# A change to a kernel

A Trainium2 kernel in Tile for eight cores. Each change is traced through the code before it is run; then its result is given, and at the end why.

## The inputs

From the reference program:

~~~python
kernel_name = 'mk_adj_resnorm_d4_adj_64_c667c9'
~~~

The reference program's inputs, by name, type and shape, before any split over the cores:

~~~text
x: bfloat16 [8, 2048, 64]
adj: bfloat16 [2048, 2048]
L0_gnn_embedding: bfloat16 [2048, 16]
L0_gnn_weight: bfloat16 [16, 3, 64, 64]
L0_gnn_bias: bfloat16 [16, 64]
L1_gnn_a: bfloat16 [128, 1]
L2_gnn_W: bfloat16 [64, 64]
L2_gnn_b: bfloat16 [64]
L3_gnn_intervention_value: bfloat16 [1, 64]
L3_gnn_W1: bfloat16 [64, 128]
L3_gnn_b1: bfloat16 [64]
L3_gnn_W2: bfloat16 [64, 64]
L3_gnn_b2: bfloat16 [64]
~~~

## The kernel

This version passes the check below.

~~~python
import concourse.bass as bass
from concourse import mybir
BF = mybir.dt.bfloat16
F32 = mybir.dt.float32
ALU = mybir.AluOpType
AF = mybir.ActivationFunctionType
AX = mybir.AxisListType
PSUM = bass.MemoryType.PSUM
GROUP = [list(range(8))]
N, C, T = 2048, 64, 16
EPS = 1e-5
TINY = 2.0 ** -100
def input_shard_spec():
    return {"x": (("core_a", "core_b", "hbm"), None, None)}
def kernel(tc, ins, outs):
    nc = tc.nc
    out = outs[0]
    V, S, P, TE = nc.vector, nc.scalar, nc.gpsimd, nc.tensor
    def mm(o, l, r, start=False, stop=True):
        TE.matmul(o, l, r, start=start, stop=stop, skip_group_check=True)
    c_, p_, w_ = (tc.tile_pool(name="const", bufs=1), tc.tile_pool(name="ps", bufs=1, space=PSUM),
                  tc.tile_pool(name="wk", bufs=1))
    with c_ as c, p_ as psum, w_ as w:
        def ps(tag, name, dt=F32):
            return psum.tile([128, 512 if dt == F32 else 1024], dt, name=name, tag=tag, bufs=2)
        S.preload_act_table_set("natural_log_exp_and_others")
        ident = c.tile([128, 128], BF, name="ident")
        V.memset(ident[:], 0.0)
        P.affine_select(out=ident[:], in_=ident[:], compare_op=ALU.not_equal, fill=1.0, base=0,
                        pattern=[[-1, 128]], channel_multiplier=1)
        AT = c.tile([128, T, N], BF, name="AT")
        xn = c.tile([128, T, C + 1], BF, name="xn", tag="n1")
        embn = c.tile([128, T, 16], BF, name="embn")
        m7 = c.tile([128, 4096], BF, name="m7", tag="M7")
        m6 = c.tile([128, 4096], BF, name="m6", tag="M6")
        w0 = m6[:, 2048:3584].rearrange("p (a b d) -> p a b d", a=8, b=3)
        wv = ins["L0_gnn_weight"].rearrange("(dp d2) k i o -> d2 i dp k o", d2=2)
        def load_AT(g):
            nc.sync.dma_start_transpose(out=AT[:, :, g * 256:(g + 1) * 256], in_=ins["adj"][g * 256:(g + 1) * 256, :])
        nc.sync.dma_start(out=embn[:], in_=ins["L0_gnn_embedding"].rearrange("(p i) d -> p i d", p=128))
        nc.sync.dma_start(out=xn[:, :, 0:C], in_=ins["x"][0].rearrange("(t p) c -> p t c", p=128))
        load_AT(0)
        for d2 in range(2):
            for k in range(3):
                nc.sync.dma_start(out=w0[d2 * 64:(d2 + 1) * 64, :, k, :], in_=wv[d2, :, :, k, :])
        for g in range(1, 8):
            load_AT(g)
        emb2 = m7[:, 2048:3072].rearrange("p (a b d) -> p a b d", a=T, b=2)
        P.memset(emb2, 0.0)
        P.memset(xn[:, :, C:C + 1], 1.0)
        b0 = c.tile([16, C], BF, name="b0")
        P.dma_start(out=b0[:], in_=ins["L0_gnn_bias"][:, :])
        acol = c.tile([64, 2], BF, name="acol")
        P.dma_start(out=acol[:], in_=ins["L1_gnn_a"].rearrange("(two c) one -> c (two one)", two=2))
        W2l = c.tile([64, C], BF, name="W2l")
        P.dma_start(out=W2l[:], in_=ins["L2_gnn_W"][:, :])
        bcol = c.tile([64, 4], BF, name="bcol")
        P.dma_start(out=bcol[:, 0:1], in_=ins["L2_gnn_b"][:].unsqueeze(1))
        P.dma_start(out=bcol[:, 1:2], in_=ins["L3_gnn_b1"][:].unsqueeze(1))
        P.dma_start(out=bcol[:, 2:3], in_=ins["L3_gnn_b2"][:].unsqueeze(1))
        P.dma_start(out=bcol[:, 3:4], in_=ins["L3_gnn_intervention_value"].rearrange("a c -> c a"))
        ivrow = c.tile([1, C], BF, name="ivrow")
        P.dma_start(out=ivrow[:], in_=ins["L3_gnn_intervention_value"][:, :])
        W1n = c.tile([64, 128], BF, name="W1n")
        P.dma_start(out=W1n[:], in_=ins["L3_gnn_W1"][:, :])
        W2n = c.tile([64, C], BF, name="W2n")
        P.dma_start(out=W2n[:], in_=ins["L3_gnn_W2"][:, :])
        sel = m7[0:64, 3072:4096].rearrange("k (a b d) -> k a b d", a=8, b=2)
        for r in range(2):
            V.tensor_copy(sel[32 * r:32 * r + 16].rearrange("k a b c -> k (a b) c"),
                          ident[32 * r:32 * r + 16, 32 * r:32 * r + 16].unsqueeze(2).to_broadcast([16, 16, C]))
        cen = c.tile([64, C], BF, name="cen")
        V.tensor_scalar(out=cen[:], in0=ident[0:64, 0:64], scalar1=1.0 / C, scalar2=None, op0=ALU.subtract)
        idup = c.tile([128, C], BF, name="idup")
        V.tensor_tensor(out=idup[:], in0=ident[:, 0:64], in1=ident[:, 64:128], op=ALU.add)
        zrow = c.tile([1, 512], BF, name="zrow")
        V.memset(zrow[:], 0.0)
        ones = c.tile([128, 128], BF, name="ones")
        V.memset(ones[:], 1.0)
        neg1 = c.tile([128, 1], F32, name="neg1")
        V.memset(neg1[:], -1.0)
        epsc = c.tile([128, 1], F32, name="epsc")
        V.memset(epsc[:], EPS)
        def zero_bank(ap):
            mm(ap, zrow[:, 0:ap.shape[0]], zrow[:, 0:ap.shape[1]], start=True, stop=False)
        for r in range(2):
            V.tensor_copy(emb2[:, :, r, 0:16], embn[:])
        embT = m7[0:64, 0:2048]
        for hh in range(2):
            pt = ps("sm", "eT", BF)
            for i in range(8):
                TE.transpose(pt[0:64, i * 128:(i + 1) * 128], emb2[:, hh * 8 + i].rearrange("p a b -> p (a b)"), ident[:])
            V.tensor_copy(embT.rearrange("k (p i) -> k i p", i=16)[:, hh * 8:(hh + 1) * 8, :],
                          pt[0:64, :].rearrange("k (i p) -> k i p", p=128))
        xd = m6[:, 0:2048].rearrange("p (a b d) -> p a b d", a=T, b=2)
        xT = c.tile([128, N], BF, name="xT", tag="A4")
        for hh in range(2):
            sl = slice(hh * 8, (hh + 1) * 8)
            V.tensor_copy(xd[:, sl], xn[:, sl, 0:C].unsqueeze(2).to_broadcast([128, 8, 2, C]))
        embq = []
        def emb_chunk(q):
            embq.append(w.tile([128, 8, 256], BF, name="embq", tag="eb", bufs=8))
            cols = slice(q * 256, (q + 1) * 256)
            for j in range(2):
                pa, pb = ps("e2", "ebA"), ps("e2", "ebB")
                for i in range(2):
                    for r, pt in enumerate((pa, pb)):
                        dp = 4 * j + 2 * r + i
                        mm(pt[:, i * 256:(i + 1) * 256], sel[32 * r:32 * r + 16, dp].rearrange("k b c -> k (b c)"),
                           embT[32 * r:32 * r + 16, cols], start=True)
                for r, pt in enumerate((pa, pb)):
                    dp = 4 * j + 2 * r
                    S.copy(embq[q][:, dp:dp + 2, :].rearrange("p a b -> p (a b)"), pt[:])
        emb_chunk(0)
        for hh in range(2):
            pt = ps("sm", "xTp", BF)
            for i in range(8):
                TE.transpose(pt[:, i * 128:(i + 1) * 128], xd[:, hh * 8 + i].rearrange("p a b -> p (a b)"), ident[:])
            V.tensor_copy(xT[:, hh * 1024:(hh + 1) * 1024], pt[:])
        emb_chunk(1)
        wc = c.tile([128, 3, 8, C], BF, name="wc")
        for k in (0, 1, 2):
            wf = w.tile([128, 8, C], F32, name="wf", tag="z", bufs=2)
            if k == 0:
                V.tensor_tensor(out=wf[:], in0=w0[:, :, 0, :], in1=w0[:, :, 2, :], op=ALU.subtract)
            else:
                V.tensor_scalar(out=wf[:], in0=w0[:, :, k, :], scalar1=float(k), scalar2=None, op0=ALU.mult)
            wm = w.tile([128, 8], F32, name="wm", tag="ss", bufs=2)
            V.tensor_reduce(out=wm[:], in_=wf[:], op=ALU.add, axis=AX.X)
            V.tensor_scalar(out=wm[:], in0=wm[:], scalar1=1.0 / C, scalar2=None, op0=ALU.mult)
            V.tensor_tensor(out=wc[:, k], in0=wf[:], in1=wm[:].unsqueeze(2).to_broadcast([128, 8, C]), op=ALU.subtract)
        bm = c.tile([16, 1], F32, name="bm")
        V.tensor_reduce(out=bm[:], in_=b0[:], op=ALU.add, axis=AX.X)
        V.tensor_scalar(out=bm[:], in0=bm[:], scalar1=1.0 / C, scalar2=None, op0=ALU.mult)
        b0c = c.tile([16, C], BF, name="b0c")
        V.tensor_scalar(out=b0c[:], in0=b0[:], scalar1=bm[:], scalar2=None, op0=ALU.subtract)
        def small(name, lhsT, rhs, rows=128):
            pt = ps("sm", name)
            mm(pt[0:rows, 0:rhs.shape[1]], lhsT, rhs, start=True)
            sb = c.tile([rows, rhs.shape[1]], BF, name=name + "s")
            V.tensor_copy(sb[:], pt[0:rows, 0:rhs.shape[1]])
            return sb
        def dupcols(name, src):
            t = c.tile([64, 2, C], BF, name=name)
            V.tensor_copy(t[:], src.unsqueeze(1).to_broadcast([64, 2, C]))
            return t[:].rearrange("k a b -> k (a b)")
        def small_matrices():
            W2ld = dupcols("W2ld", W2l[:])
            W2nd = dupcols("W2nd", W2n[:])
            bb = c.tile([64, 2, 128], BF, name="bb")
            V.tensor_copy(bb[:, 0, :], bcol[:, 0:1].to_broadcast([64, 128]))
            V.tensor_copy(bb[:, 1, :], bcol[:, 2:3].to_broadcast([64, 128]))
            L2W = small("L2W", W2ld, cen[:])
            L2b = small("L2b", bb[:, 0, :], cen[:])
            L3W2 = small("L3W2", W2nd, cen[:])
            L3b2 = small("L3b2", bb[:, 1, :], cen[:])
            W1T = []
            for k in range(2):
                pt = ps("sm", "w1t", BF)
                for h in range(2):
                    TE.transpose(pt[h * 64:(h + 1) * 64, 0:64], W1n[:, k * 64:(k + 1) * 64], ident[0:64, 0:64])
                sb = c.tile([128, C], BF, name=f"W1T{k}")
                V.tensor_copy(sb[:], pt[:, 0:64])
                W1T.append(sb)
            Um = small("Um", W2nd, W1T[0][0:64, :])
            Vm = small("Vm", W2nd, W1T[1][0:64, :])
            gb = small("gb", bb[:, 1, :], W1T[1][0:64, :])
            b1c = c.tile([128, 2], F32, name="b1c")
            w1ad = dupcols("w1ad", W1T[0][0:64, :])
            iddup = dupcols("iddup", ident[0:64, 0:64])
            pt = ps("sm", "b1p")
            mm(pt[:, 0:1], iddup, bcol[:, 1:2], start=True)
            mm(pt[:, 1:2], iddup, bcol[:, 1:2], start=True, stop=False)
            mm(pt[:, 1:2], w1ad, bcol[:, 2:3])
            V.tensor_copy(b1c[:], pt[:, 0:2])
            a1b = c.tile([64, 128], BF, name="a1b")
            V.tensor_copy(a1b[:], acol[:, 0:1].to_broadcast([64, 128]))
            return L2W, L2b, L3W2, L3b2, W1T, Um, Vm, gb, b1c, a1b
        R0 = [ps("r", "R0") for _ in range(2)]
        T2 = [ps("t2", "T2") for _ in range(2)]
        for t_ in R0 + T2:
            zero_bank(t_[:])
        def r_slot(t):
            return R0[t // 8][:, (t % 8) * 64:(t % 8 + 1) * 64]
        def z_chunk(k, src, q, eng, tag):
            z = w.tile([128, 8, 256], BF, name="z" + tag, tag=tag, bufs=2)
            eng.tensor_tensor(out=z[:], in0=embq[q][:], in1=src.unsqueeze(1).to_broadcast([128, 8, 256]), op=ALU.mult)
            for i in range(2):
                for dp in range(8):
                    mm(r_slot(q * 2 + i), z[:, dp, i * 128:(i + 1) * 128], wc[:, k, dp, :])
        for t in range(T):
            mm(r_slot(t), xT[0:64, t * 128:(t + 1) * 128], cen[:])
            mm(r_slot(t), embT[0:16, t * 128:(t + 1) * 128], b0c[:])
        MT = []
        T1 = c.tile([128, T, 2, C], BF, name="T1d", tag="T1d")
        rsum = c.tile([128, T], F32, name="rsum")
        def t2_pair(p, m):
            for h in range(2):
                q = 2 * p + h
                mm(T2[p // 2][h * 64:(h + 1) * 64, (p % 2) * 256:(p % 2 + 1) * 256], T1[:, m, 0, :],
                   AT[:, m, q * 256:(q + 1) * 256])
        def z0(q, eng):
            z_chunk(0, xT[:, q * 256:(q + 1) * 256], q, eng, "z0" if eng is P else "z")
        for q in range(8):
            pt = ps("sm", "t1p")
            for i in range(2):
                t = 2 * q + i
                for m in range(T):
                    mm(pt[:, i * 65:(i + 1) * 65], AT[:, m, t * 128:(t + 1) * 128], xn[:, m, :],
                       start=(m == 0), stop=(m == T - 1))
            pv = pt[:, 0:130].rearrange("p (a b) -> p a b", b=65)
            S.copy(T1[:, 2 * q:2 * q + 2], pv[:, :, 0:C].unsqueeze(2).to_broadcast([128, 2, 2, C]))
            V.tensor_copy(rsum[:, 2 * q:2 * q + 2].unsqueeze(2), pv[:, :, C:C + 1])
            if q < 6:
                emb_chunk(q + 2)
            t1T = w.tile([128, 256], BF, name="t1T", tag="tt", bufs=4)
            pt = ps("sm", "t1Tp", BF)
            for i in range(2):
                TE.transpose(pt[:, i * 128:(i + 1) * 128], T1[:, 2 * q + i].rearrange("p a b -> p (a b)"), ident[:])
            V.tensor_copy(t1T[:], pt[:, 0:256])
            if q % 2:
                p = q // 2
                for m in range(4 * p):
                    t2_pair(p, m)
                for pp_ in range(p + 1):
                    for m in range(4 * p, 4 * p + 4):
                        t2_pair(pp_, m)
            z_chunk(1, t1T[:], q, V, "z")
            z0(q, V if q in (0, 1) else P)
            MT.append(c.tile([128, T, 256], BF, name="MT", tag=f"M{q}"))
            V.tensor_scalar(out=MT[q][:], in0=AT[:, :, q * 256:(q + 1) * 256],
                            scalar1=0.5, scalar2=None, op0=ALU.is_gt)
            if q == 1:
                L2W, L2b, L3W2, L3b2, W1T, Um, Vm, gb, b1c, a1b = small_matrices()
        def rstd(cen_sq, n, name):
            ss = w.tile([128, 8], F32, name=name + "s", tag="ss", bufs=2)
            V.tensor_reduce(out=ss[:, 0:n], in_=cen_sq, op=ALU.add, axis=AX.X)
            rs = w.tile([128, 8], F32, name=name + "r", tag="rs", bufs=2)
            S.activation(rs[:, 0:n], ss[:, 0:n], AF.Ln, scale=1.0 / C, bias=epsc[:])
            S.activation(rs[:, 0:n], rs[:, 0:n], AF.Exp, scale=-0.5)
            return rs[:, 0:n].unsqueeze(2).to_broadcast([128, n, C])
        def ln(dst, r, name):
            sq = w.tile([128, 4, C], F32, name=name + "q", tag="f", bufs=4)
            S.activation(sq[:].rearrange("p a b -> p (a b)"), r, AF.Square)
            V.tensor_tensor(out=dst, in0=r.rearrange("p (a b) -> p a b", b=C), in1=rstd(sq[:], 4, name), op=ALU.mult)
        h1 = c.tile([128, T, C], BF, name="h1")
        G = c.tile([128, N], BF, name="G", tag="A4")
        H = c.tile([128, T], F32, name="H")
        E2 = c.tile([128, T], F32, name="E2")
        Eh = c.tile([128, T, C + 1], BF, name="Eh", tag="n1")
        for p in range(4):
            for h in range(2):
                t2T = w.tile([128, 256], BF, name="t2T", tag="tt", bufs=4)
                src = T2[p // 2][h * 64:(h + 1) * 64, (p % 2) * 256:(p % 2 + 1) * 256]
                S.copy(t2T[0:64, :], src)
                S.copy(t2T[64:128, :], src)
                q = 2 * p + h
                z_chunk(2, t2T[:], q, P if q in (1, 4) else V, "z0" if q in (1, 4) else "z")
            sl, cs = slice(4 * p, 4 * p + 4), slice(p * 512, (p + 1) * 512)
            ln(h1[:, sl], R0[p // 2][:, (p % 2) * 256:(p % 2 + 1) * 256], "l0")
            h1T = w.tile([64, 512], BF, name="h1T", tag="h1T", bufs=2)
            pt = ps("sm", "h1Tp", BF)
            for i in range(4):
                TE.transpose(pt[0:64, i * 128:(i + 1) * 128], h1[:, 4 * p + i, :], ident[:])
            S.copy(h1T[:], pt[0:64, 0:512])
            pt = ps("sm", "s1p")
            mm(pt[:], a1b[:], h1T[:], start=True)
            S.activation(G[:, cs], pt[:], AF.Exp, scale=-0.8)
            s2 = ps("sm", "s2p")
            for i in range(4):
                t = 4 * p + i
                mm(s2[:, i:i + 1], h1T[:, i * 128:(i + 1) * 128], acol[:, 1:2], start=True)
            S.activation(H[:, sl], s2[:, 0:4], AF.Exp, scale=-0.8)
            S.activation(E2[:, sl], s2[:, 0:4], AF.Exp)
            P.tensor_tensor(out=Eh[:, sl, 0:C], in0=h1[:, sl], in1=E2[:, sl].unsqueeze(2).to_broadcast([128, 4, C]), op=ALU.mult)
            P.tensor_copy(Eh[:, sl, C:C + 1], E2[:, sl].unsqueeze(2))
        hsd = c.tile([1, 4, C + 1], BF, name="hsd")
        V.memset(hsd[:], N * TINY)
        POOL_U = ({1, 4}, {1, 4})
        ACT_U = ({0, 2, 3, 5, 6}, {0, 2, 3, 6})
        def l1_post(o, q):
            sl = slice(4 * q, 4 * q + 4)
            o = o[:, 0:260].rearrange("p (a b) -> p a b", b=C + 1)
            bc = lambda a: a.unsqueeze(2).to_broadcast([128, 4, C])
            rd = w.tile([128, 4], F32, name="rd", tag="rd", bufs=2)
            V.reciprocal(out=rd[:], in_=o[:, :, C])
            u = w.tile([128, 4, C], F32, name="u", tag="f", bufs=4)
            V.tensor_tensor(out=u[:], in0=o[:, :, 0:C], in1=bc(rd[:]), op=ALU.mult)
            e = w.tile([128, 4, C], F32, name="e", tag="f", bufs=4)
            S.activation(e[:], u[:], AF.Exp)
            V.scalar_tensor_tensor(out=e[:], in0=e[:], scalar=1.0, in1=h1[:, sl, :], op0=ALU.min, op1=ALU.add)
            V.scalar_tensor_tensor(out=u[:], in0=u[:], scalar=0.0, in1=e[:], op0=ALU.max, op1=ALU.add)
            mu = w.tile([128, 4], F32, name="mu", tag="mu", bufs=2)
            V.tensor_reduce(out=mu[:], in_=u[:], op=ALU.add, axis=AX.X)
            V.tensor_scalar(out=mu[:], in0=mu[:], scalar1=1.0 / C, scalar2=None, op0=ALU.mult)
            V.tensor_tensor(out=u[:], in0=u[:], in1=bc(mu[:]), op=ALU.subtract)
            S.activation(e[:], u[:], AF.Square)
            V.tensor_tensor(out=h2[:, sl, :], in0=u[:], in1=rstd(e[:], 4, "l1"), op=ALU.mult)
            P.tensor_tensor(out=h2b[:, sl, :], in0=h2[:, sl, :], in1=L2b[:].unsqueeze(1).to_broadcast([128, 4, C]), op=ALU.add)
        for hf in range(2):
            O = [ps("e2" if hf else "t2", "O") for _ in range(2)]
            for o in O:
                zero_bank(o[:, 0:260])
            for jp in range(8):
                act, eng = jp in ACT_U[hf], (P if jp in POOL_U[hf] else V)
                pm = w.tile([128, 2, 1024], BF, name="pm", tag="eb", bufs=8)
                pp = w.tile([128, 2, 1024], BF, name="pp", tag="z0" if jp % 2 else "z", bufs=2)
                g = G[:, hf * 1024:(hf + 1) * 1024]
                for jj in range(2):
                    j = 2 * jp + jj
                    if act:
                        S.activation(pm[:, jj, :], g, AF.Relu, scale=H[:, j:j + 1], bias=neg1[:])
                    else:
                        V.tensor_scalar(out=pm[:, jj, :], in0=g, scalar1=H[:, j:j + 1], scalar2=1.0, op0=ALU.mult, op1=ALU.max)
                for q in range(4):
                    eng.tensor_tensor(out=pp[:, :, q * 256:(q + 1) * 256], in0=pm[:, :, q * 256:(q + 1) * 256],
                                      in1=MT[hf * 4 + q][:, 2 * jp:2 * jp + 2, :], op=ALU.mult)
                for jj in range(2):
                    j = 2 * jp + jj
                    for t in range(8):
                        slot = O[t // 4][:, (t % 4) * 65:(t % 4 + 1) * 65]
                        if act:
                            mm(slot, MT[hf * 4 + t // 2][:, j, (t % 2) * 128:(t % 2 + 1) * 128], Eh[:, j, :])
                        mm(slot, pp[:, jj, t * 128:(t + 1) * 128], Eh[:, j, :])
            if hf == 0:
                hs = ps("sm", "hs")
                for t in range(T):
                    mm(hs[0:1, 0:C], ones[:, 0:1], h1[:, t, :], start=(t == 0), stop=(t == T - 1))
                S.activation(hsd[:, :, 0:C], hs[0:1, 0:C].unsqueeze(1).to_broadcast([1, 4, C]), AF.Copy, scale=TINY)
            for i in range(2):
                mm(O[i][:, 0:260], ones[0:1, :], hsd[:].rearrange("k a b -> k (a b)"))
            if hf == 0:
                m0 = c.tile([128, 2, T, C], BF, name="m0", tag="M0")
                h2, h2b = m0[:, 0], m0[:, 1]
            for i in range(2):
                l1_post(O[i], hf * 2 + i)
        rdeg = c.tile([128, T], F32, name="rdeg")
        V.tensor_scalar(out=rdeg[:], in0=rsum[:], scalar1=1.0, scalar2=None, op0=ALU.add)
        V.reciprocal(out=rdeg[:], in_=rdeg[:])
        rdb = c.tile([128, 1024], BF, name="rdb", tag="T1d")
        for b in range(2):
            pt = ps("sm", "rdp")
            for t in range(8 * b, 8 * b + 8):
                h, i = (t // 4) % 2, t % 4
                dg = w.tile([128, 128], BF, name="dg", tag="dg", bufs=2)
                P.tensor_scalar(out=dg[:], in0=ident[:], scalar1=rdeg[:, t:t + 1], scalar2=1.0, op0=ALU.mult, op1=ALU.mult)
                mm(pt[h * 64:(h + 1) * 64, i * 128:(i + 1) * 128], ones[:, 0:64], dg[:], start=True)
            S.copy(rdb[:, b * 512:(b + 1) * 512], pt[:])
        def apply_A(acc, src, ms, b, start=False):
            for m in ms:
                for h in range(2):
                    q = 2 * b + h
                    mm(acc[b][h * 64:(h + 1) * 64, :], src[m], AT[:, m, q * 512:(q + 1) * 512], start=(start and m == ms[0]))
        LO, HI = list(range(8)), list(range(8, 16))
        acc = [ps("r", "l2a") for _ in range(2)]
        h2l = [h2[:, m, :] for m in range(T)]
        def add_self(b):
            for i in range(4):
                for h in range(2):
                    mm(acc[b][h * 64:(h + 1) * 64, i * 128:(i + 1) * 128], h2[:, 8 * b + 4 * h + i, :], ident[:])
        apply_A(acc, h2l, LO, 0, True)
        apply_A(acc, h2l, LO, 1, True)
        add_self(0)
        m1 = c.tile([128, 4, 1024], BF, name="m1", tag="M1")
        agT, h3T, v0T = m1[:, 0], m1[:, 1], m1[:, 2]
        h3 = m1[:, 3].rearrange("p (a b) -> p a b", b=C)
        v00 = c.tile([128, C], BF, name="v00")
        for b in range(2):
            apply_A(acc, h2l, HI, b)
            if b:
                add_self(1)
            cs = slice(b * 512, (b + 1) * 512)
            for hc in range(2):
                ch = slice(b * 512 + hc * 256, b * 512 + (hc + 1) * 256)
                V.tensor_tensor(out=agT[:, ch], in0=acc[b][:, hc * 256:(hc + 1) * 256], in1=rdb[:, ch], op=ALU.mult)
            tp = ps("e2", "h3Tp", BF)
            for h in range(2):
                q = 2 * b + h
                rq = ps("sm", "rq")
                mm(rq[:, 0:256], ident[:], h2b[:, 4 * q:4 * q + 4, :].rearrange("p a b -> p (a b)"), start=True, stop=False)
                for i in range(4):
                    mm(rq[:, i * 64:(i + 1) * 64], agT[h * 64:(h + 1) * 64, b * 512 + i * 128:b * 512 + (i + 1) * 128],
                       L2W[h * 64:(h + 1) * 64, :])
                ln(h3[:, 4 * q:4 * q + 4, :], rq[:, 0:256], "l2")
                for i in range(4):
                    TE.transpose(tp[h * 64:(h + 1) * 64, i * 128:(i + 1) * 128], h3[:, 4 * q + i, :], ident[:])
                if q == 0:
                    P.tensor_copy(v00[:], h3[:, 0, :])
                    P.tensor_copy(v00[0:1, :], ivrow[:])
            S.copy(h3T[:, cs], tp[:, 0:512])
            P.tensor_copy(v0T[:, cs], h3T[:, cs])
            if b == 0:
                P.tensor_copy(v0T[0:64, 0:1], bcol[:, 3:4])
        pk = c.tile([128, 4, 1024], BF, name="pk", tag="M2")
        eT, hT = pk[:, 0, :], pk[:, 1, :]
        acc = [ps("t2", "ea") for _ in range(2)]
        v0l = [v00[:]] + [h3[:, m, :] for m in range(1, T)]
        apply_A(acc, v0l, LO, 0, True)
        apply_A(acc, v0l, LO, 1, True)
        def g_half(g, hT, b):
            for h in range(2):
                q = 2 * b + h
                gp = ps("sm", "gp")
                for i in range(4):
                    mm(gp[:, i * 64:(i + 1) * 64], hT[h * 64:(h + 1) * 64, b * 512 + i * 128:b * 512 + (i + 1) * 128],
                       Vm[h * 64:(h + 1) * 64, :], start=True)
                V.tensor_tensor(out=g[:, q * 4:(q + 1) * 4, :], in0=gp[:, 0:256].rearrange("p (a b) -> p a b", b=C),
                                in1=gb[:].unsqueeze(1).to_broadcast([128, 4, C]), op=ALU.add)
        m3 = c.tile([128, 4, 1024], BF, name="m3", tag="M3")
        g = m3[:, 0].rearrange("p (a b) -> p a b", b=C)
        for b in range(2):
            cs = slice(b * 512, (b + 1) * 512)
            apply_A(acc, v0l, HI, b)
            S.copy(eT[:, cs], acc[b][:])
            pre = ps("r", "pre1")
            for h in range(2):
                hs_ = slice(h * 64, (h + 1) * 64)
                mm(pre[hs_, :], W1T[0][hs_, :], v0T[hs_, cs], start=True, stop=False)
                mm(pre[hs_, :], W1T[1][hs_, :], eT[hs_, cs])
            S.activation(hT[:, cs], pre[:], AF.Relu, bias=b1c[:, 0:1])
            g_half(g, hT, b)
        for step in range(2):
            acc = [ps("e2" if step else "r", "sa") for _ in range(2)]
            hTn = pk[:, 2 + step, :]
            gl = [g[:, m, :] for m in range(T)]
            gn = m3[:, 1].rearrange("p (a b) -> p a b", b=C) if step == 0 else None
            for b in range(2):
                cs = slice(b * 512, (b + 1) * 512)
                for h in range(2):
                    hs_ = slice(h * 64, (h + 1) * 64)
                    mm(acc[b][hs_, :], Um[hs_, :], hT[hs_, cs], start=True, stop=False)
            apply_A(acc, gl, LO, 0)
            apply_A(acc, gl, LO, 1)
            for b in range(2):
                cs = slice(b * 512, (b + 1) * 512)
                apply_A(acc, gl, HI, b)
                S.activation(hTn[:, cs], acc[b][:], AF.Relu, bias=b1c[:, 1:2])
                if gn is not None:
                    g_half(gn, hTn, b)
            hT, g = hTn, gn
        for b in range(2):
            y = m3[:, 2 + b, 0:512].rearrange("p (q i c) -> p q i c", q=2, i=4)
            every = c.tile([128, 8, 512], BF, name="every", tag=f"M{4 + b}")
            for h in range(2):
                hs_ = slice(h * 64, (h + 1) * 64)
                rq = ps("sm", "rqf")
                mm(rq[:, 0:256], ident[:], L3b2[:].unsqueeze(1).to_broadcast([128, 4, C]), start=True, stop=False)
                for i in range(4):
                    cols = slice(b * 512 + i, (b + 1) * 512, 4)
                    o = rq[:, i * 64:(i + 1) * 64]
                    mm(o, h3T[hs_, cols], idup[hs_, :])
                    mm(o, hT[hs_, cols], L3W2[hs_, :])
                ln(y[:, h], rq[:, 0:256], "lf")
            with tc.collective(replica_groups=GROUP, shared_outs=[every[:]], sems=1) as cc:
                (recv,) = cc.sems
                inc = cc.remote_dma_broadcast_einops(every[:], y.rearrange("p q i c -> p (q i c)"), remote_sem=recv,
                                                     repeat="R p f -> S p R f")
                cc.wait_inc(recv, inc, acquire=[every[:]])
            for bt in range(8):
                nc.sync.dma_start(
                    out=out[bt, b * 1024:(b + 1) * 1024, :].rearrange("(q p i) c -> p q (i c)", q=2, p=128),
                    in_=every[:, bt, :].rearrange("p (q f) -> p q f", q=2))
~~~

## The check

Each version is built for the chip and then run in the instruction-level simulator with its race detector on. The run must end, and the outputs must be finite and agree with the reference within bounds. A version can fail by a data race, a semaphore race, a deadlock, NaN or inf, wrong values, a read of memory that it has not written, or a refusal by the build. The simulator fills memory that was never written with NaN and refuses most reads of bytes that still belong to an earlier tile. Tile gives a tile its slot at its first write; tiles of one tag take their slots in the order in which the code first writes them, while other ready work may be reordered; a deadlock over slots is found when the kernel is built.

## Change 1, to the kernel above

~~~diff
--- before.py
+++ after.py
@@ -23,31 +23,34 @@
     with c_ as c, p_ as psum, w_ as w:
         def ps(tag, name, dt=F32):
             return psum.tile([128, 512 if dt == F32 else 1024], dt, name=name, tag=tag, bufs=2)
+        AT = c.tile([128, T, N], BF, name="AT")
+        xn = c.tile([128, T, C + 1], BF, name="xn", tag="n1")
+        embn = c.tile([128, T, 16], BF, name="embn")
+        mc = c.tile([128, 8192], BF, name="mc", tag="MC")
+        embT = mc[0:64, 0:2048]
+        emb2 = mc[:, 2048:3072].rearrange("p (a b d) -> p a b d", a=T, b=2)
+        sel = mc[0:64, 3072:4096].rearrange("k (a b d) -> k a b d", a=8, b=2)
+        xd = mc[:, 4096:6144].rearrange("p (a b d) -> p a b d", a=T, b=2)
+        w0 = mc[:, 6144:7680].rearrange("p (a b d) -> p a b d", a=8, b=3)
+        wv = ins["L0_gnn_weight"].rearrange("(dp d2) k i o -> d2 i dp k o", d2=2)
+        order = tc.manual_schedule()
+        order.__enter__()
+        def load_AT(g):
+            nc.sync.dma_start_transpose(out=AT[:, :, g * 256:(g + 1) * 256], in_=ins["adj"][g * 256:(g + 1) * 256, :])
+        nc.sync.dma_start(out=embn[:], in_=ins["L0_gnn_embedding"].rearrange("(p i) d -> p i d", p=128))
+        nc.sync.dma_start(out=xn[:, :, 0:C], in_=ins["x"][0].rearrange("(t p) c -> p t c", p=128))
+        load_AT(0)
+        for k in (1, 0, 2):
+            for d2 in range(2):
+                nc.sync.dma_start(out=w0[d2 * 64:(d2 + 1) * 64, :, k, :], in_=wv[d2, :, :, k, :])
+        for g in range(1, 8):
+            load_AT(g)
         S.preload_act_table_set("natural_log_exp_and_others")
         ident = c.tile([128, 128], BF, name="ident")
         V.memset(ident[:], 0.0)
         P.affine_select(out=ident[:], in_=ident[:], compare_op=ALU.not_equal, fill=1.0, base=0,
                         pattern=[[-1, 128]], channel_multiplier=1)
-        AT = c.tile([128, T, N], BF, name="AT")
-        xn = c.tile([128, T, C + 1], BF, name="xn", tag="n1")
-        embn = c.tile([128, T, 16], BF, name="embn")
-        m7 = c.tile([128, 4096], BF, name="m7", tag="M7")
-        m6 = c.tile([128, 4096], BF, name="m6", tag="M6")
-        w0 = m6[:, 2048:3584].rearrange("p (a b d) -> p a b d", a=8, b=3)
-        wv = ins["L0_gnn_weight"].rearrange("(dp d2) k i o -> d2 i dp k o", d2=2)
-        def load_AT(g):
-            nc.sync.dma_start_transpose(out=AT[:, :, g * 256:(g + 1) * 256], in_=ins["adj"][g * 256:(g + 1) * 256, :])
-        nc.sync.dma_start(out=embn[:], in_=ins["L0_gnn_embedding"].rearrange("(p i) d -> p i d", p=128))
-        nc.sync.dma_start(out=xn[:, :, 0:C], in_=ins["x"][0].rearrange("(t p) c -> p t c", p=128))
-        load_AT(0)
-        for d2 in range(2):
-            for k in range(3):
-                nc.sync.dma_start(out=w0[d2 * 64:(d2 + 1) * 64, :, k, :], in_=wv[d2, :, :, k, :])
-        for g in range(1, 8):
-            load_AT(g)
-        emb2 = m7[:, 2048:3072].rearrange("p (a b d) -> p a b d", a=T, b=2)
-        P.memset(emb2, 0.0)
-        P.memset(xn[:, :, C:C + 1], 1.0)
+        V.memset(emb2, 0.0)
         b0 = c.tile([16, C], BF, name="b0")
         P.dma_start(out=b0[:], in_=ins["L0_gnn_bias"][:, :])
         acol = c.tile([64, 2], BF, name="acol")
@@ -65,14 +68,6 @@
         P.dma_start(out=W1n[:], in_=ins["L3_gnn_W1"][:, :])
         W2n = c.tile([64, C], BF, name="W2n")
         P.dma_start(out=W2n[:], in_=ins["L3_gnn_W2"][:, :])
-        sel = m7[0:64, 3072:4096].rearrange("k (a b d) -> k a b d", a=8, b=2)
-        for r in range(2):
-            V.tensor_copy(sel[32 * r:32 * r + 16].rearrange("k a b c -> k (a b) c"),
-                          ident[32 * r:32 * r + 16, 32 * r:32 * r + 16].unsqueeze(2).to_broadcast([16, 16, C]))
-        cen = c.tile([64, C], BF, name="cen")
-        V.tensor_scalar(out=cen[:], in0=ident[0:64, 0:64], scalar1=1.0 / C, scalar2=None, op0=ALU.subtract)
-        idup = c.tile([128, C], BF, name="idup")
-        V.tensor_tensor(out=idup[:], in0=ident[:, 0:64], in1=ident[:, 64:128], op=ALU.add)
         zrow = c.tile([1, 512], BF, name="zrow")
         V.memset(zrow[:], 0.0)
         ones = c.tile([128, 128], BF, name="ones")
@@ -81,22 +76,32 @@
         V.memset(neg1[:], -1.0)
         epsc = c.tile([128, 1], F32, name="epsc")
         V.memset(epsc[:], EPS)
+        hsd = c.tile([1, 4, C + 1], BF, name="hsd")
+        V.memset(hsd[:], N * TINY)
+        cen = c.tile([64, C], BF, name="cen")
+        V.tensor_scalar(out=cen[:], in0=ident[0:64, 0:64], scalar1=1.0 / C, scalar2=None, op0=ALU.subtract)
         def zero_bank(ap):
             mm(ap, zrow[:, 0:ap.shape[0]], zrow[:, 0:ap.shape[1]], start=True, stop=False)
+        R0 = [ps("r", "R0") for _ in range(2)]
+        T2 = [ps("t2", "T2") for _ in range(2)]
+        for t_ in R0 + T2:
+            zero_bank(t_[:])
         for r in range(2):
             V.tensor_copy(emb2[:, :, r, 0:16], embn[:])
-        embT = m7[0:64, 0:2048]
+        for r in range(2):
+            V.tensor_copy(sel[32 * r:32 * r + 16].rearrange("k a b c -> k (a b) c"),
+                          ident[32 * r:32 * r + 16, 32 * r:32 * r + 16].unsqueeze(2).to_broadcast([16, 16, C]))
         for hh in range(2):
             pt = ps("sm", "eT", BF)
             for i in range(8):
                 TE.transpose(pt[0:64, i * 128:(i + 1) * 128], emb2[:, hh * 8 + i].rearrange("p a b -> p (a b)"), ident[:])
-            V.tensor_copy(embT.rearrange("k (p i) -> k i p", i=16)[:, hh * 8:(hh + 1) * 8, :],
-                          pt[0:64, :].rearrange("k (i p) -> k i p", p=128))
-        xd = m6[:, 0:2048].rearrange("p (a b d) -> p a b d", a=T, b=2)
+            (S.copy if hh else V.tensor_copy)(embT.rearrange("k (p i) -> k i p", i=16)[:, hh * 8:(hh + 1) * 8, :],
+                                              pt[0:64, :].rearrange("k (i p) -> k i p", p=128))
         xT = c.tile([128, N], BF, name="xT", tag="A4")
         for hh in range(2):
             sl = slice(hh * 8, (hh + 1) * 8)
             V.tensor_copy(xd[:, sl], xn[:, sl, 0:C].unsqueeze(2).to_broadcast([128, 8, 2, C]))
+        V.memset(xn[:, :, C:C + 1], 1.0)
         embq = []
         def emb_chunk(q):
             embq.append(w.tile([128, 8, 256], BF, name="embq", tag="eb", bufs=8))
@@ -119,7 +124,7 @@
             V.tensor_copy(xT[:, hh * 1024:(hh + 1) * 1024], pt[:])
         emb_chunk(1)
         wc = c.tile([128, 3, 8, C], BF, name="wc")
-        for k in (0, 1, 2):
+        def weights(k):
             wf = w.tile([128, 8, C], F32, name="wf", tag="z", bufs=2)
             if k == 0:
                 V.tensor_tensor(out=wf[:], in0=w0[:, :, 0, :], in1=w0[:, :, 2, :], op=ALU.subtract)
@@ -129,78 +134,85 @@
             V.tensor_reduce(out=wm[:], in_=wf[:], op=ALU.add, axis=AX.X)
             V.tensor_scalar(out=wm[:], in0=wm[:], scalar1=1.0 / C, scalar2=None, op0=ALU.mult)
             V.tensor_tensor(out=wc[:, k], in0=wf[:], in1=wm[:].unsqueeze(2).to_broadcast([128, 8, C]), op=ALU.subtract)
+        def r_slot(t):
+            return R0[t // 8][:, (t % 8) * 64:(t % 8 + 1) * 64]
+        def z_mul(src, q, eng):
+            tag = "z0" if eng is P else "z"
+            z = w.tile([128, 8, 256], BF, name="z" + tag, tag=tag, bufs=2)
+            eng.tensor_tensor(out=z[:], in0=embq[q][:], in1=src.unsqueeze(1).to_broadcast([128, 8, 256]), op=ALU.mult)
+            return z
+        def z_mm(z, k, q):
+            for i in range(2):
+                for dp in range(8):
+                    mm(r_slot(q * 2 + i), z[:, dp, i * 128:(i + 1) * 128], wc[:, k, dp, :])
+        def z0(q, eng):
+            return z_mul(xT[:, q * 256:(q + 1) * 256], q, eng)
+        T1 = c.tile([128, T, 2, C], BF, name="T1d", tag="T1d")
+        rsum = c.tile([128, T], F32, name="rsum")
+        MT = [c.tile([128, T, 1024], BF, name="MA", tag="MA"), c.tile([128, T, 512], BF, name="MB", tag="MB"), None]
+        def mask(q):
+            lo = q * 256
+            if q == 6:
+                MT[2] = c.tile([128, T, 512], BF, name="MCm", tag="MC")
+            dst = MT[0][:, :, lo:lo + 256] if q < 4 else MT[q // 2 - 1][:, :, (q % 2) * 256:(q % 2 + 1) * 256]
+            V.tensor_scalar(out=dst, in0=AT[:, :, lo:lo + 256], scalar1=0.5, scalar2=None, op0=ALU.is_gt)
+        def t2_pair(p, m):
+            for h in range(2):
+                q = 2 * p + h
+                mm(T2[p // 2][h * 64:(h + 1) * 64, (p % 2) * 256:(p % 2 + 1) * 256], T1[:, m, 0, :],
+                   AT[:, m, q * 256:(q + 1) * 256])
+        def dupcols(name, src):
+            t = c.tile([64, 2, C], BF, name=name)
+            V.tensor_copy(t[:], src.unsqueeze(1).to_broadcast([64, 2, C]))
+            return t[:].rearrange("k a b -> k (a b)")
+        sm = {}
+        def small_a():
+            W2ld = dupcols("W2ld", W2l[:])
+            sm["W2nd"] = dupcols("W2nd", W2n[:])
+            bb = c.tile([64, 2, 128], BF, name="bb")
+            V.tensor_copy(bb[:, 0, :], bcol[:, 0:1].to_broadcast([64, 128]))
+            V.tensor_copy(bb[:, 1, :], bcol[:, 2:3].to_broadcast([64, 128]))
+            sm["bb"] = bb
+            sm["iddup"] = dupcols("iddup", ident[0:64, 0:64])
+            sm["a1b"] = c.tile([64, 128], BF, name="a1b")
+            V.tensor_copy(sm["a1b"][:], acol[:, 0:1].to_broadcast([64, 128]))
+            sm["idup"] = c.tile([128, C], BF, name="idup")
+            V.tensor_tensor(out=sm["idup"][:], in0=ident[:, 0:64], in1=ident[:, 64:128], op=ALU.add)
+            pt = ps("sm", "sa")
+            for i, l in enumerate((W2ld, bb[:, 0, :], sm["W2nd"], bb[:, 1, :])):
+                mm(pt[:, i * 64:(i + 1) * 64], l, cen[:], start=True)
+            sa = c.tile([128, 4, C], BF, name="sma")
+            V.tensor_copy(sa[:].rearrange("p a b -> p (a b)"), pt[:, 0:256])
+            sm["a"] = sa
+            pt = ps("sm", "w1t", BF)
+            for k in range(2):
+                for h in range(2):
+                    TE.transpose(pt[h * 64:(h + 1) * 64, k * 64:(k + 1) * 64], W1n[:, k * 64:(k + 1) * 64], ident[0:64, 0:64])
+            sm["W1T"] = c.tile([128, 2, C], BF, name="W1T")
+            V.tensor_copy(sm["W1T"][:].rearrange("p a b -> p (a b)"), pt[:, 0:128])
+            sm["w1ad"] = dupcols("w1ad", sm["W1T"][0:64, 0, :])
+        def small_b():
+            W1T, bb, W2nd = sm["W1T"], sm["bb"], sm["W2nd"]
+            pt = ps("sm", "sb")
+            mm(pt[:, 0:128], W2nd, W1T[0:64].rearrange("p a b -> p (a b)"), start=True)
+            mm(pt[:, 128:192], bb[:, 1, :], W1T[0:64, 1, :], start=True)
+            mm(pt[:, 192:193], sm["iddup"], bcol[:, 1:2], start=True)
+            mm(pt[:, 193:194], sm["iddup"], bcol[:, 1:2], start=True, stop=False)
+            mm(pt[:, 193:194], sm["w1ad"], bcol[:, 2:3])
+            sb = c.tile([128, 3, C], BF, name="smb")
+            V.tensor_copy(sb[:].rearrange("p a b -> p (a b)"), pt[:, 0:192])
+            sm["b"] = sb
+            sm["b1c"] = c.tile([128, 2], F32, name="b1c")
+            V.tensor_copy(sm["b1c"][:], pt[:, 192:194])
         bm = c.tile([16, 1], F32, name="bm")
         V.tensor_reduce(out=bm[:], in_=b0[:], op=ALU.add, axis=AX.X)
         V.tensor_scalar(out=bm[:], in0=bm[:], scalar1=1.0 / C, scalar2=None, op0=ALU.mult)
         b0c = c.tile([16, C], BF, name="b0c")
         V.tensor_scalar(out=b0c[:], in0=b0[:], scalar1=bm[:], scalar2=None, op0=ALU.subtract)
-        def small(name, lhsT, rhs, rows=128):
-            pt = ps("sm", name)
-            mm(pt[0:rows, 0:rhs.shape[1]], lhsT, rhs, start=True)
-            sb = c.tile([rows, rhs.shape[1]], BF, name=name + "s")
-            V.tensor_copy(sb[:], pt[0:rows, 0:rhs.shape[1]])
-            return sb
-        def dupcols(name, src):
-            t = c.tile([64, 2, C], BF, name=name)
-            V.tensor_copy(t[:], src.unsqueeze(1).to_broadcast([64, 2, C]))
-            return t[:].rearrange("k a b -> k (a b)")
-        def small_matrices():
-            W2ld = dupcols("W2ld", W2l[:])
-            W2nd = dupcols("W2nd", W2n[:])
-            bb = c.tile([64, 2, 128], BF, name="bb")
-            V.tensor_copy(bb[:, 0, :], bcol[:, 0:1].to_broadcast([64, 128]))
-            V.tensor_copy(bb[:, 1, :], bcol[:, 2:3].to_broadcast([64, 128]))
-            L2W = small("L2W", W2ld, cen[:])
-            L2b = small("L2b", bb[:, 0, :], cen[:])
-            L3W2 = small("L3W2", W2nd, cen[:])
-            L3b2 = small("L3b2", bb[:, 1, :], cen[:])
-            W1T = []
-            for k in range(2):
-                pt = ps("sm", "w1t", BF)
-                for h in range(2):
-                    TE.transpose(pt[h * 64:(h + 1) * 64, 0:64], W1n[:, k * 64:(k + 1) * 64], ident[0:64, 0:64])
-                sb = c.tile([128, C], BF, name=f"W1T{k}")
-                V.tensor_copy(sb[:], pt[:, 0:64])
-                W1T.append(sb)
-            Um = small("Um", W2nd, W1T[0][0:64, :])
-            Vm = small("Vm", W2nd, W1T[1][0:64, :])
-            gb = small("gb", bb[:, 1, :], W1T[1][0:64, :])
-            b1c = c.tile([128, 2], F32, name="b1c")
-            w1ad = dupcols("w1ad", W1T[0][0:64, :])
-            iddup = dupcols("iddup", ident[0:64, 0:64])
-            pt = ps("sm", "b1p")
-            mm(pt[:, 0:1], iddup, bcol[:, 1:2], start=True)
-            mm(pt[:, 1:2], iddup, bcol[:, 1:2], start=True, stop=False)
-            mm(pt[:, 1:2], w1ad, bcol[:, 2:3])
-            V.tensor_copy(b1c[:], pt[:, 0:2])
-            a1b = c.tile([64, 128], BF, name="a1b")
-            V.tensor_copy(a1b[:], acol[:, 0:1].to_broadcast([64, 128]))
-            return L2W, L2b, L3W2, L3b2, W1T, Um, Vm, gb, b1c, a1b
-        R0 = [ps("r", "R0") for _ in range(2)]
-        T2 = [ps("t2", "T2") for _ in range(2)]
-        for t_ in R0 + T2:
-            zero_bank(t_[:])
-        def r_slot(t):
-            return R0[t // 8][:, (t % 8) * 64:(t % 8 + 1) * 64]
-        def z_chunk(k, src, q, eng, tag):
-            z = w.tile([128, 8, 256], BF, name="z" + tag, tag=tag, bufs=2)
-            eng.tensor_tensor(out=z[:], in0=embq[q][:], in1=src.unsqueeze(1).to_broadcast([128, 8, 256]), op=ALU.mult)
-            for i in range(2):
-                for dp in range(8):
-                    mm(r_slot(q * 2 + i), z[:, dp, i * 128:(i + 1) * 128], wc[:, k, dp, :])
-        for t in range(T):
-            mm(r_slot(t), xT[0:64, t * 128:(t + 1) * 128], cen[:])
-            mm(r_slot(t), embT[0:16, t * 128:(t + 1) * 128], b0c[:])
-        MT = []
-        T1 = c.tile([128, T, 2, C], BF, name="T1d", tag="T1d")
-        rsum = c.tile([128, T], F32, name="rsum")
-        def t2_pair(p, m):
-            for h in range(2):
-                q = 2 * p + h
-                mm(T2[p // 2][h * 64:(h + 1) * 64, (p % 2) * 256:(p % 2 + 1) * 256], T1[:, m, 0, :],
-                   AT[:, m, q * 256:(q + 1) * 256])
-        def z0(q, eng):
-            z_chunk(0, xT[:, q * 256:(q + 1) * 256], q, eng, "z0" if eng is P else "z")
+        weights(1)
+        weights(0)
+        zz = {0: z0(0, V)}
+        pend = []
         for q in range(8):
             pt = ps("sm", "t1p")
             for i in range(2):
@@ -211,27 +223,51 @@
             pv = pt[:, 0:130].rearrange("p (a b) -> p a b", b=65)
             S.copy(T1[:, 2 * q:2 * q + 2], pv[:, :, 0:C].unsqueeze(2).to_broadcast([128, 2, 2, C]))
             V.tensor_copy(rsum[:, 2 * q:2 * q + 2].unsqueeze(2), pv[:, :, C:C + 1])
-            if q < 6:
-                emb_chunk(q + 2)
+            p = q // 2
+            if q % 2:
+                for m in range(4 * p):
+                    t2_pair(p, m)
+            for a_ in pend:
+                z_mm(*a_)
+            pend = []
+            if q == 0:
+                for t in range(T):
+                    mm(r_slot(t), xT[0:64, t * 128:(t + 1) * 128], cen[:])
+                    mm(r_slot(t), embT[0:16, t * 128:(t + 1) * 128], b0c[:])
             t1T = w.tile([128, 256], BF, name="t1T", tag="tt", bufs=4)
             pt = ps("sm", "t1Tp", BF)
             for i in range(2):
                 TE.transpose(pt[:, i * 128:(i + 1) * 128], T1[:, 2 * q + i].rearrange("p a b -> p (a b)"), ident[:])
             V.tensor_copy(t1T[:], pt[:, 0:256])
             if q % 2:
-                p = q // 2
-                for m in range(4 * p):
-                    t2_pair(p, m)
                 for pp_ in range(p + 1):
                     for m in range(4 * p, 4 * p + 4):
                         t2_pair(pp_, m)
-            z_chunk(1, t1T[:], q, V, "z")
-            z0(q, V if q in (0, 1) else P)
-            MT.append(c.tile([128, T, 256], BF, name="MT", tag=f"M{q}"))
-            V.tensor_scalar(out=MT[q][:], in0=AT[:, :, q * 256:(q + 1) * 256],
-                            scalar1=0.5, scalar2=None, op0=ALU.is_gt)
+            if q < 6:
+                emb_chunk(q + 2)
+                zz[q + 2] = z0(q + 2, P)
+            if q == 2:
+                weights(2)
+            z = z_mul(t1T[:], q, V)
+            pend.append((z, 1, q))
+            if q == 0:
+                pend.append((zz[0], 0, 0))
             if q == 1:
-                L2W, L2b, L3W2, L3b2, W1T, Um, Vm, gb, b1c, a1b = small_matrices()
+                pend.append((z0(1, V), 0, 1))
+            if 2 <= q < 6:
+                pend.append((zz[q], 0, q))
+            if q == 3:
+                small_a()
+            if q == 4:
+                small_b()
+            if q == 1:
+                mask(0)
+            if q >= 1:
+                mask(q)
+        L2W, L2b, L3W2, L3b2 = (sm["a"][:, i, :] for i in range(4))
+        W1T = [sm["W1T"][:, k, :] for k in range(2)]
+        Um, Vm, gb = (sm["b"][:, i, :] for i in range(3))
+        b1c, a1b, idup = sm["b1c"], sm["a1b"], sm["idup"]
         def rstd(cen_sq, n, name):
             ss = w.tile([128, 8], F32, name=name + "s", tag="ss", bufs=2)
             V.tensor_reduce(out=ss[:, 0:n], in_=cen_sq, op=ALU.add, axis=AX.X)
@@ -248,6 +284,9 @@
         H = c.tile([128, T], F32, name="H")
         E2 = c.tile([128, T], F32, name="E2")
         Eh = c.tile([128, T, C + 1], BF, name="Eh", tag="n1")
+        order.__exit__(None, None, None)
+        for a_ in pend + [(zz[6], 0, 6), (zz[7], 0, 7)]:
+            z_mm(*a_)
         for p in range(4):
             for h in range(2):
                 t2T = w.tile([128, 256], BF, name="t2T", tag="tt", bufs=4)
@@ -255,7 +294,7 @@
                 S.copy(t2T[0:64, :], src)
                 S.copy(t2T[64:128, :], src)
                 q = 2 * p + h
-                z_chunk(2, t2T[:], q, P if q in (1, 4) else V, "z0" if q in (1, 4) else "z")
+                z_mm(z_mul(t2T[:], q, P if q == 3 else V), 2, q)
             sl, cs = slice(4 * p, 4 * p + 4), slice(p * 512, (p + 1) * 512)
             ln(h1[:, sl], R0[p // 2][:, (p % 2) * 256:(p % 2 + 1) * 256], "l0")
             h1T = w.tile([64, 512], BF, name="h1T", tag="h1T", bufs=2)
@@ -274,8 +313,6 @@
             S.activation(E2[:, sl], s2[:, 0:4], AF.Exp)
             P.tensor_tensor(out=Eh[:, sl, 0:C], in0=h1[:, sl], in1=E2[:, sl].unsqueeze(2).to_broadcast([128, 4, C]), op=ALU.mult)
             P.tensor_copy(Eh[:, sl, C:C + 1], E2[:, sl].unsqueeze(2))
-        hsd = c.tile([1, 4, C + 1], BF, name="hsd")
-        V.memset(hsd[:], N * TINY)
         POOL_U = ({1, 4}, {1, 4})
         ACT_U = ({0, 2, 3, 5, 6}, {0, 2, 3, 6})
         def l1_post(o, q):
@@ -296,7 +333,7 @@
             V.tensor_tensor(out=u[:], in0=u[:], in1=bc(mu[:]), op=ALU.subtract)
             S.activation(e[:], u[:], AF.Square)
             V.tensor_tensor(out=h2[:, sl, :], in0=u[:], in1=rstd(e[:], 4, "l1"), op=ALU.mult)
-            P.tensor_tensor(out=h2b[:, sl, :], in0=h2[:, sl, :], in1=L2b[:].unsqueeze(1).to_broadcast([128, 4, C]), op=ALU.add)
+            P.tensor_tensor(out=h2b[:, sl, :], in0=h2[:, sl, :], in1=L2b.unsqueeze(1).to_broadcast([128, 4, C]), op=ALU.add)
         for hf in range(2):
             O = [ps("e2" if hf else "t2", "O") for _ in range(2)]
             for o in O:
@@ -312,15 +349,15 @@
                         S.activation(pm[:, jj, :], g, AF.Relu, scale=H[:, j:j + 1], bias=neg1[:])
                     else:
                         V.tensor_scalar(out=pm[:, jj, :], in0=g, scalar1=H[:, j:j + 1], scalar2=1.0, op0=ALU.mult, op1=ALU.max)
-                for q in range(4):
-                    eng.tensor_tensor(out=pp[:, :, q * 256:(q + 1) * 256], in0=pm[:, :, q * 256:(q + 1) * 256],
-                                      in1=MT[hf * 4 + q][:, 2 * jp:2 * jp + 2, :], op=ALU.mult)
+                for M, lo, hi in ([(MT[0], 0, 1024)], [(MT[1], 0, 512), (MT[2], 512, 1024)])[hf]:
+                    eng.tensor_tensor(out=pp[:, :, lo:hi], in0=pm[:, :, lo:hi], in1=M[:, 2 * jp:2 * jp + 2, :], op=ALU.mult)
                 for jj in range(2):
                     j = 2 * jp + jj
                     for t in range(8):
                         slot = O[t // 4][:, (t % 4) * 65:(t % 4 + 1) * 65]
                         if act:
-                            mm(slot, MT[hf * 4 + t // 2][:, j, (t % 2) * 128:(t % 2 + 1) * 128], Eh[:, j, :])
+                            M = MT[0][:, j, t * 128:(t + 1) * 128] if hf == 0 else MT[1 + t // 4][:, j, (t % 4) * 128:(t % 4 + 1) * 128]
+                            mm(slot, M, Eh[:, j, :])
                         mm(slot, pp[:, jj, t * 128:(t + 1) * 128], Eh[:, j, :])
             if hf == 0:
                 hs = ps("sm", "hs")
@@ -330,8 +367,8 @@
             for i in range(2):
                 mm(O[i][:, 0:260], ones[0:1, :], hsd[:].rearrange("k a b -> k (a b)"))
             if hf == 0:
-                m0 = c.tile([128, 2, T, C], BF, name="m0", tag="M0")
-                h2, h2b = m0[:, 0], m0[:, 1]
+                late = c.tile([128, 14, T, C], BF, name="late", tag="MA")
+                h2, h2b = late[:, 0], late[:, 1]
             for i in range(2):
                 l1_post(O[i], hf * 2 + i)
         rdeg = c.tile([128, T], F32, name="rdeg")
@@ -361,9 +398,9 @@
         apply_A(acc, h2l, LO, 0, True)
         apply_A(acc, h2l, LO, 1, True)
         add_self(0)
-        m1 = c.tile([128, 4, 1024], BF, name="m1", tag="M1")
-        agT, h3T, v0T = m1[:, 0], m1[:, 1], m1[:, 2]
-        h3 = m1[:, 3].rearrange("p (a b) -> p a b", b=C)
+        flat = lambda k: late[:, k].rearrange("p a b -> p (a b)")
+        agT, h3T, v0T = flat(2), flat(3), flat(4)
+        h3 = late[:, 5]
         v00 = c.tile([128, C], BF, name="v00")
         for b in range(2):
             apply_A(acc, h2l, HI, b)
@@ -391,8 +428,7 @@
             P.tensor_copy(v0T[:, cs], h3T[:, cs])
             if b == 0:
                 P.tensor_copy(v0T[0:64, 0:1], bcol[:, 3:4])
-        pk = c.tile([128, 4, 1024], BF, name="pk", tag="M2")
-        eT, hT = pk[:, 0, :], pk[:, 1, :]
+        eT, hT = flat(6), flat(7)
         acc = [ps("t2", "ea") for _ in range(2)]
         v0l = [v00[:]] + [h3[:, m, :] for m in range(1, T)]
         apply_A(acc, v0l, LO, 0, True)
@@ -405,9 +441,8 @@
                     mm(gp[:, i * 64:(i + 1) * 64], hT[h * 64:(h + 1) * 64, b * 512 + i * 128:b * 512 + (i + 1) * 128],
                        Vm[h * 64:(h + 1) * 64, :], start=True)
                 V.tensor_tensor(out=g[:, q * 4:(q + 1) * 4, :], in0=gp[:, 0:256].rearrange("p (a b) -> p a b", b=C),
-                                in1=gb[:].unsqueeze(1).to_broadcast([128, 4, C]), op=ALU.add)
-        m3 = c.tile([128, 4, 1024], BF, name="m3", tag="M3")
-        g = m3[:, 0].rearrange("p (a b) -> p a b", b=C)
+                                in1=gb.unsqueeze(1).to_broadcast([128, 4, C]), op=ALU.add)
+        g = late[:, 10]
         for b in range(2):
             cs = slice(b * 512, (b + 1) * 512)
             apply_A(acc, v0l, HI, b)
@@ -421,9 +456,9 @@
             g_half(g, hT, b)
         for step in range(2):
             acc = [ps("e2" if step else "r", "sa") for _ in range(2)]
-            hTn = pk[:, 2 + step, :]
+            hTn = flat(8 + step)
             gl = [g[:, m, :] for m in range(T)]
-            gn = m3[:, 1].rearrange("p (a b) -> p a b", b=C) if step == 0 else None
+            gn = late[:, 11] if step == 0 else None
             for b in range(2):
                 cs = slice(b * 512, (b + 1) * 512)
                 for h in range(2):
@@ -439,12 +474,12 @@
                     g_half(gn, hTn, b)
             hT, g = hTn, gn
         for b in range(2):
-            y = m3[:, 2 + b, 0:512].rearrange("p (q i c) -> p q i c", q=2, i=4)
-            every = c.tile([128, 8, 512], BF, name="every", tag=f"M{4 + b}")
+            y = flat(12 + b)[:, 0:512].rearrange("p (q i c) -> p q i c", q=2, i=4)
+            every = c.tile([128, 8, 512], BF, name="every", tag="MC" if b else "MB")
             for h in range(2):
                 hs_ = slice(h * 64, (h + 1) * 64)
                 rq = ps("sm", "rqf")
-                mm(rq[:, 0:256], ident[:], L3b2[:].unsqueeze(1).to_broadcast([128, 4, C]), start=True, stop=False)
+                mm(rq[:, 0:256], ident[:], L3b2.unsqueeze(1).to_broadcast([128, 4, C]), start=True, stop=False)
                 for i in range(4):
                     cols = slice(b * 512 + i, (b + 1) * 512, 4)
                     o = rq[:, i * 64:(i + 1) * 64]
~~~

### Trace

1. The hunks, in the diff's order.
- Head: `m7` and `m6` (8 KiB per partition each) become `mc` [128, 8192] bf16, tag MC, 16 KiB. `tc.manual_schedule()` is entered; loads come first; the `emb2` memset moves to V.
- Constants: `hsd`, `cen`, the four zeroed banks `R0`/`T2` and `sel` are moved; one `embT` copy goes to ScalarE; the ones column of `xn` is set by V.
- `weights(k)`, `z_mul`, `z_mm`, `mask`, `small_a` and `small_b` replace the inline code. Masks become `MA` (1024 columns), `MB` and `MC` (512 each).
- Main loop: products are deferred through `pend`; `zz[q + 2]` is made ahead in tag z0 (2 slots).
- After the loop: the order is exited, the leftover `z_mm` run, and one layer-2 product moves between Pool and V.
- Tail: `late` (tag MA) replaces `m0`, `m1`, `pk` and `m3`; `every` uses MB, then MC.

2. Space. Old M0 to M7: 8 × 8192 = 65536 bytes per partition. New: MA 16·1024·2 = 32768, MB 16384, MC 16384; sum 65536. `late` is 14·16·64·2 = 28672, inside MA. `every` is 8·512·2 = 8192, inside MB and MC. The small matrices are regrouped at about the same size. No growth.

3. Layout of `mc`. `embT` 0–2047, `emb2` 2048–3071, `sel` 3072–4095, `xd` 4096–6143, `w0` 6144–7679 (8·3·64 = 1536). Disjoint. `sel` is read only at rows 32r to 32r+15, which its copies write. `emb2` is wholly zeroed before its 16-column copies, on the same engine under Tile's dependencies. All of `embT` is written: i 0–7 by V and 8–15 by `S.copy`; ScalarE may read bf16 from PSUM and write bf16 to SBUF.

4. Can `MCm` enter tag MC while `mc` is in use? Its first write is `mask(6)` at q = 6. The last reader of `sel` and `embT` is `emb_chunk(7)`, at q = 5; `w0` is last read by `weights(2)` at q = 2; `xd` before the loop. Every reader precedes `mask(6)` in the code. Closed.

5. Tag z, 2 slots, in first-write order: wf1 s0, wf0 s1, zz0 s0, t1z0 s1 (q=0), t1z1 s1 and z0(1) s0 (q=1), wf2 s1 and t1z2 s0 (q=2), t1z3 s1, t1z4 s0, and so on. zz0 and t1z0 are consumed by `for a_ in pend` at q = 1, before t1z1 is written. The pair of q = 1 is consumed at q = 2, before `weights(2)`. t1z2 is consumed at q = 3, before t1z4. Every release precedes its reuse in code order.

6. Tag z0 differs. zz2 s0 (q=0), zz3 s1 (q=1), zz4 s0 at q = 2. The reader of zz2 is appended to `pend` later in q = 2 and issued at q = 3. So Pool's write of zz4 waits on a TensorE instruction that stands later in the code. Is there a cycle? TensorE between them does the q = 2 transposes and `emb_chunk(4)`, then q = 3's t1p, `t2_pair` and the `pend` matmuls. Those need t1z2 (V) and zz2 (Pool, done earlier). V and ScalarE up to there wait on PSUM from TensorE and on no later Pool work. zz4 itself is needed only at q = 5.

7. The same for the rest: zz5 (q=3) waits for zz3's matmuls at q = 4; zz6 (q=4) for zz4's at q = 5; zz7 (q=5) for zz5's at q = 6. zz6 and zz7 are read after the loop, and no third pair follows within the ordered region. With order kept per engine there is no cycle. If `manual_schedule` demanded one global order for slots, step 6 would stop the build. The body of that manager is left out.

8. PSUM. Tags sm, e2, r and t2, two banks each: 8. `zero_bank` marks all 512 columns of `R0` and `T2`, and every later matmul there has `start=False`, so all accumulate. In `small_b` each start clears the bank's bits; the only accumulating column, 193, has its start and its add adjacent, with no start between. As the Trainium skill's PSUM page states, `first_mm` clears bits and leaves data, so the finished columns survive. In `small_a` nothing accumulates.

9. Counts into `R0`. k=1: t1z0 to t1z6 inside the loop, t1z7 left in `pend` and run after the exit. k=0: q=0, q=1, zz2 to zz5 inside, zz6 and zz7 after. k=2: eight in the p loop. The `cen` and `b0c` terms: once per t at q = 0. `wc[:, 2]` is written at q = 2, before its use. Each term appears exactly once.

10. `t2_pair`: at q = 7, p = 3, m 0–11 come first for pair 3, then m 12–15 for all pairs. At q = 1, p = 0, the first range is empty and m 0–3 run after T1 tiles 0–3. Each (p, m) occurs once, and T1[m] is written before use.

11. Masks. q=1 runs `mask(0)` and `mask(1)`, then one each for 2 to 7. q=4,5 go to `MT[1]` halves 0 and 1; q=6,7 to `MT[2]`. In hf = 1, t = 5 picks `MT[1 + 1][:, j, 128:256]`, which is column 1024 + 640. Correct. The multiply with lo/hi 0–512 and 512–1024 matches.

12. Small matrices. `sa` order W2ld, bb0, W2nd, bb1 gives L2W, L2b, L3W2, L3b2. `sb`: columns 0–63 W1T0 gives Um, 64–127 W1T1 gives Vm, 128–191 gb; 192–193 b1c. `small_a` runs at q = 3 and `small_b` at q = 4, before any use. The names are now APs, and their `[:]` is dropped where they are unsqueezed. `idup` is rebound from `sm["idup"]`.

13. `late` in MA: its first write is by `l1_post` after hf = 0; `MT[0]` is read only in hf = 0, so it can be freed. Slices: h2 0, h2b 1, agT 2, h3T 3, v0T 4, h3 5, eT 6, hT 7, 8 and 9, g 10, gn 11, y 12 and 13. None is reused while live. `every` in MB and MC follows hf = 1, the last reader of those masks; `shared_outs=[every[:]]` keeps the handshake for remote writes.

14. Engine legality: Pool touches only SBUF (`z0`, layer-2 q = 3). V's two-input operations start at the same partition. `xn`'s ones column is set after `xd` is copied and before t1p. Tag n1 (`Eh`) and A4 (`G`) are first written in the p loop, after the readers of `xn` and `xT` in the ordered part.

15. Weighing. Values, space, banks and initialisation all close. The riskiest access is zz4's write into the slot of zz2 before the code issues zz2's reader; `pend.append((zz[q], 0, q))`, flushed by TensorE without waiting on Pool's zz4, closes it for per-engine order. The residual risk is a slot deadlock at build. The forecast is a pass.

Verdict before the run: it passes the check (chance of passing: 64 in 100).

### Result

The version passed the check.

## Why change 1 passed

A near version deadlocked:

~~~text
concourse.bass_interp.DeadlockException: Deadlock detected!
Tile O_1479 (needed by I-1481, InstMatmult from kernel.py::20) is waiting for a slot of tag 't2' of pool 'ps' (bufs=2); all of that tag's slots are held by T2_163, T2_164.
Tile wf_356 (needed by I-357, InstTensorScalarPtr from kernel.py::132) is waiting for a slot of tag 'z' of pool 'wk' (bufs=2); all of that tag's slots are held by zz_261, zz_354.
If the tiles on a line above must be live at the same time, raise bufs= for their tag or give some of them another tag.
[cut]
~~~

From that version to this one:

~~~diff
--- before.py
+++ after.py
@@ -210,4 +210,6 @@
         b0c = c.tile([16, C], BF, name="b0c")
         V.tensor_scalar(out=b0c[:], in0=b0[:], scalar1=bm[:], scalar2=None, op0=ALU.subtract)
+        weights(1)
+        weights(0)
         zz = {0: z0(0, V)}
         pend = []
@@ -245,13 +247,12 @@
                 emb_chunk(q + 2)
                 zz[q + 2] = z0(q + 2, P)
+            if q == 2:
+                weights(2)
             z = z_mul(t1T[:], q, V)
             pend.append((z, 1, q))
             if q == 0:
-                weights(1)
-                weights(0)
                 pend.append((zz[0], 0, 0))
             if q == 1:
                 pend.append((z0(1, V), 0, 1))
-                weights(2)
             if 2 <= q < 6:
                 pend.append((zz[q], 0, q))
~~~

The tightest place is tag `z`, which has two slots shared by `wf` and the V-made `z` tiles. Each slot returns only when its reader runs, and the readers of `z` tiles are `z_mm` matmuls deferred through `pend` to the next trip.

In the passing version `weights(1)` and `weights(0)` stand before `zz = {0: z0(0, V)}`. Each `wf` is consumed by V's own subtraction into `wc`, so both slots come free without TensorE. Then `zz[0]` and the q = 0 product take them, and their matmuls are issued at q = 1 before the next two tiles. `weights(2)` comes after the q = 2 flush of `pend`, before that trip's `z_mul`.

The near version called `weights(1)` after `zz[0]` and the q = 0 `z_mul` had been written. Its message says so: `wf_356` waits for tag 'z', held by `zz_261, zz_354`. Those tiles are freed only by matmuls that read `wc[:, 1]` and `wc[:, 0]`, which the blocked `weights` calls would have written. That is a cycle. The `O_1479` line, with `T2_163, T2_164` holding 't2', is likely a consequence: the later `T2` readers never ran.

The rule, two slots freed by their last reader, comes from the code's `bufs=2` and the message.

On a chip. No chip run of this version is shown, and a pass in the simulator leaves that open.

The trace in hindsight. The forecast was right. Step 5 decided it: its order wf1, wf0, zz0, t1z0 is the one the near version broke, though it never says that `wc` must be written before the `z` tiles' readers can run. Step 9 adds "`wc[:, 2]` is written at q = 2, before its use".

Step 5's "t1z2 is consumed at q = 3, before t1z4" holds: by its own list t1z2 is in s0, and t1z4 takes s0 at q = 4. Step 1 has a false item: "one layer-2 product moves between Pool and V". The old line gave Pool q = 1 and q = 4 and the new one gives it only q = 3, so three products change engine. The verdict does not rest on it.

Step 7 left open the body of `manual_schedule`; the pass settles that the z0 order builds, not how the manager works. Step 2's sums recount.

To carry over. When products are deferred behind a tag of two slots, check that every tile sharing the tag which those products' readers depend on, here `wf` through `wc`, is written and consumed before the deferred tiles fill both slots.
